# A change to a kernel

A Trainium2 kernel in raw Bass. Each change is traced through the code before it is run; then its result is given, and at the end why.

## The inputs

From the reference program:

~~~python
kernel_name = 'mk_prb_d2_jaxref_r4_c7d531'
~~~

The reference program's inputs, by name, type and shape:

~~~text
L0_attn_hidden_states: float32 [4, 1024, 256]
L0_attn_alpha: float32 [1, 1, 256]
L0_attn_fc_w: float32 [256, 256]
L0_attn_fc_b: float32 [256]
L0_attn_fc_r_w: float32 [256, 256]
L0_attn_fc_r_b: float32 [256]
L0_attn_fc_i_w: float32 [256, 256]
L0_attn_fc_i_b: float32 [256]
L0_attn_fc_gate_w: float32 [256, 256]
L0_attn_fc_gate_b: float32 [256]
L0_attn_norm_w: float32 [256]
L0_attn_norm2_w: float32 [256]
L0_attn_mlp_gate_w: float32 [768, 256]
L0_attn_mlp_gate_b: float32 [768]
L0_attn_mlp_fc_w: float32 [768, 256]
L0_attn_mlp_fc_b: float32 [768]
L0_attn_out_w: float32 [256, 768]
L0_attn_out_b: float32 [256]
L0_ffn_fast_b: float32 [16, 16]
L0_ffn_w_fc: float32 [1024, 256]
L0_ffn_w_proj: float32 [256, 1024]
L0_ffn_u: float32 [1024, 16]
L0_ffn_v: float32 [16, 256]
L0_ffn_gate: float32 []
L1_attn_norm_w: float32 [256]
L1_attn_skip_w: float32 [512, 256]
L1_attn_in_w: float32 [512, 256]
L1_attn_conv_w: float32 [512, 4]
L1_attn_conv_b: float32 [512]
L1_attn_wd1: float32 [64, 512]
L1_attn_wd2: float32 [512, 64]
L1_attn_wd2_b: float32 [512]
L1_attn_wB: float32 [16, 512]
L1_attn_wC: float32 [16, 512]
L1_attn_A_log: float32 [512, 16]
L1_attn_W_D: float32 [512]
L1_attn_out_w: float32 [256, 512]
L1_ffn_gate_w: float32 [256, 8]
L1_ffn_gate_b: float32 [8]
L1_ffn_w1: float32 [8, 256, 2048]
L1_ffn_b1: float32 [8, 2048]
L1_ffn_w2: float32 [8, 1024, 256]
L1_ffn_b2: float32 [8, 256]
~~~

## The kernel

This version passes the check below. Parts that the changes do not touch are left out, as marked.

~~~python
import math
from contextlib import ExitStack
import concourse.bass as bass
from concourse import mybir
P = 128
F32 = mybir.dt.float32
F32R = mybir.dt.float32r
BF16 = mybir.dt.bfloat16
I32 = mybir.dt.int32
U32 = mybir.dt.uint32
ALU = mybir.AluOpType
ACT = mybir.ActivationFunctionType
AX_X = mybir.AxisListType.X
NTOK = 4096
SEQ = 1024
D = 256
KD = D // P
T = 512
NCH = NTOK // T
CPS = SEQ // T
SUB = T // P
MLP = 768
KM = MLP // P
HID = 1024
KH = HID // P
# ... lines 26 to 29 left out
BANKS = 8
# ... lines 31 to 42 left out
NE = 8
TOPK = 2
FF = 1024
KF = FF // P
NJ = NTOK // P
NPICK = TOPK * NJ
S = 256
# ... lines 50 to 53 left out
EXT = 4
REC = D + EXT
FMS = 4
def layer0(nc, dram):
    for name, shape in (("rec", (NSLOT, REC)), ("ext", (P, NJ, EXT))):
        dram[name] = nc.dram_tensor("scratch_" + name, shape, F32, kind="Internal").ap()
# ... lines 60 to 66 left out
    with ExitStack() as ctx:
        def sb(name, shape, dt=F32):
            return ctx.enter_context(nc.sbuf_tensor(name, shape, dt))
        def sem(name):
            return ctx.enter_context(nc.semaphore(name))
        bank = [ctx.enter_context(nc.psum_tensor(f"bank{i}", [P, T], F32)) for i in range(BANKS)]
# ... lines 73 to 78 left out
        brow = sb("brow", [P, D])
# ... lines 80 to 92 left out
        sp = sb("sp", [P, 3, KD])
# ... lines 94 to 100 left out
        xn1 = sb("xn1", [P, SUB, D])
# ... lines 102 to 135 left out
        drained = [sem(f"drained{i}") for i in range(BANKS)]
# ... lines 137 to 151 left out
        s_ln = sem("s_ln")
# ... lines 153 to 168 left out
        def wait_filled(eng, g, c):
            b, i = place[g]
            eng.wait_ge(filled[b], c * uses + (uses + i + 1))
        def wait_drained(eng, g, c):
            b, i = place[g]
            eng.wait_ge(drained[b], c * uses + (uses + i + 1))
# ... lines 175 to 291 left out
            def decay(c):
                for k in range(KD):
                    wait_drained(act, f"R{k}", c)
                    if k == 0:
                        act.wait_ge(s_scan, (c + 1) * KD + KD)
                    act.activation(aT[:, k], rT[:, k], ACT.Exp, scale=ca[:, k:k + 1]).then_inc(s_a, 1)
# ... lines 298 to 346 left out
            def step(ins, then_wait=True):
                ins.then_inc(s_prep, 1)
                n[0] += 1
                if then_wait:
                    dve.wait_ge(s_prep, n[0])
# ... lines 352 to 495 left out
        def _(pe):
# ... lines 497 to 503 left out
            for a in range(2):
                for k in range(KD):
                    last = mm(bank[1 + a][:], inv_d[:], wabs[:, k, a], start=(k == 0), stop=(k == KD - 1))
            last.then_inc(p_prep, 1)
            wabs = abs_j.rearrange("p k (a n) -> p (k a) n", a=2)
            for k in range(KH):
                last = mm(bank[3][:, 0:D], inv_h[:], wabs[:, k], start=(k == 0), stop=(k == KH - 1))
            last.then_inc(p_prep, 1)
            pe.wait_ge(s_prep, LOWZ_STEP)
            for k in range(KD):
                for a in range(2):
                    last = mm(bank[4 + 2 * k + a][:], low_z[:, k * P:(k + 1) * P], low_u[:, a * T:(a + 1) * T],
# ... lines 516 to 519 left out
            first = order.index("XT0")
# ... lines 521 to 525 left out
            def product(g, w, cols, rhs, nk, c, ready=None):
# ... lines 527 to 532 left out
                for k in range(nk):
                    if ready is not None:
                        ready(1, k)
                    last = mm(ps(g)[:], w[0][:, k, cols], rhs[1][:, k], start=False, stop=(k == nk - 1))
                inc_filled(last, g)
            def turn(g, src, k, c):
                wait_bank(pe, g, c)
                for s in range(SUB):
                    last = pe.transpose(ps(g)[:, s * P:(s + 1) * P], src[:, s, k * P:(k + 1) * P], ident[:])
# ... lines 542 to 563 left out
            with pe.Fori(0, NCH) as c:
# ... lines 565 to 571 left out
                for m in range(KH):
                    if m == FMS:
                        wait_bank(pe, "MS", c)
                        for k in range(KD):
                            pe.wait_ge(s_sq, c * KD + (k + 1))
                            last = mm(ps("MS")[:], inv_d[:], sq[:, k], start=(k == 0), stop=(k == KD - 1))
# ... lines 578 to 585 left out
                for j in range(2):
                    wait_bank(pe, f"O{j}", c)
                    for s in (2 * j, 2 * j + 1):
                        cols = slice(s * P, (s + 1) * P)
# ... lines 590 to 597 left out
                        for m in range(KM):
                            if s == 0:
                                wait_drained(pe, f"MF{m}", c)
                            last = mm(out, mT[:, m, cols], w_o[:, m], start=False, stop=(s % 2 == 1 and m == KM - 1),
# ... lines 602 to 610 left out
                for s in range(SUB):
                    for k in range(KD):
                        if s == 0:
                            wait_drained(pe, f"N{k}", c)
                        last = mm(ps("L")[:, s * 8:(s + 1) * 8], xn1T[:, k, s * P:(s + 1) * P], gw[:, k],
# ... lines 616 to 619 left out
E_IN = 512
KE = E_IN // P
NST = 16
DR = 64
TAPS = 4
PAD = TAPS - 1
# ... lines 626 to 628 left out
for _name, _n in (("norm_w", KD), ("conv_w", KE * TAPS), ("conv_b", KE), ("dt_b", KE), ("A_log", KE * NST),
                  ("W_D", KE)):
    V1[_name] = _at
    _at += _n
NV1 = _at
def mamba(nc, dram):
    HALF = KE // 2
    NB = 5
    NA = 4
    NG = 4
    NU = 2 * NST
# ... lines 640 to 646 stand in the diff
        p = q - 1 if g[0] == "O" else q + 2 if g[:2] == "IN" else q + 1
# ... lines 648 to 653 stand in the diff
    with ExitStack() as ctx:
        def sb(name, shape, dt=F32):
            return ctx.enter_context(nc.sbuf_tensor("m_" + name, shape, dt))
        def sem(name):
            return ctx.enter_context(nc.semaphore("m_" + name))
        y = ctx.enter_context(nc.psum_tensor("m_y", [P, HALF, T], F32))
        da = [ctx.enter_context(nc.psum_tensor(f"m_da{i}", [P, T], F32)) for i in range(NA)]
        cb = ctx.enter_context(nc.psum_tensor("m_cb", [P, T], F32))
        rb = ctx.enter_context(nc.psum_tensor("m_rb", [P, T], F32))
        dram["held"] = ExitStack()
        first = dram["held"].enter_context(nc.sbuf_tensor("m_first", [P, KE * (PAD + 2 * T) + 2 * KD * E_IN], F32))
        w_first = dram["held"].enter_context(nc.semaphore("m_w_first"))
        dram["first"], dram["w_first"] = first, w_first
        xpad = first[:, 0:KE * (PAD + 2 * T)].rearrange("p (e t) -> p e t", e=KE)
        w_si = first[:, KE * (PAD + 2 * T):].rearrange("p (k n) -> p k n", k=KD)
# ... lines 669 to 671 left out
        w_dt = sb("w_dt", [DR, E_IN])
# ... lines 673 to 677 left out
        xr = sb("xr", [P, KD, T])
        xres = xr[:].rearrange("p k t -> p (k t)").rearrange("p (s d) -> p s d", d=D)
        spare = sb("spare", [P, 4, KE, T])
        cv, ez, w, lw = spare[:, 1], spare[:, 1], spare[:, 2], spare[:, 3]
        y1 = [[spare[:, 0, 0:HALF], spare[:, 0, HALF:KE]], [sb("y1", [P, HALF, T])[:]] * 2]
        bcr = spare[DR:DR + 2 * NST, 1, KE - 1]
        pk = spare[:, 2:4]
        xs = [sb(f"xs{h}", [P, KE, T]) for h in range(2)]
        sk = [sb(f"sk{h}", [P, KE, T]) for h in range(2)]
        dl = [sb(f"dl{h}", [P, KE, T]) for h in range(2)]
        ux = [sb(f"ux{h}", [P, KE, T]) for h in range(2)]
        drb = sb("drb", [DR + 2 * NST, T])
        dr = drb[0:DR]
        brow = drb[DR:DR + 2 * NST]
        bc3 = [sb(f"bc3{h}", [3 * 2 * NST, T], BF16) for h in range(2)]
        bc2 = spare[DR:DR + 2 * NST, 1, KE - 2].bitcast(BF16)[:, 0:T]
        diag = sb("diag", [P, KE, P])
        bb = sb("bb", [P, 2, NG, T])
        work = sb("work", [P, NB + 4, HALF, T])
        bx, hc = work[:, 0:NB], work[:, NB:NB + 4]
        rows = sb("rows", [P, 2, REC])
        hh = sb("hh", [P, 2, HALF, T])
        mo = sb("mo", [P, 2, D])
# ... lines 701 to 706 stand in the diff
            n = math.prod(shape[1:])
            at = used[0]
            used[0] += n
            assert used[0] <= plan.shape[1]
            flat = plan[0:shape[0], at:at + n]
            if dt is not F32:
                flat = flat.bitcast(dt)
            names = "abc"[:len(shape) - 1]
            return flat.rearrange(f"p ({' '.join(names)}) -> p {' '.join(names)}", **dict(zip(names, shape[1:])))
        lg, m8, i8 = part([P, NJ, NE]), part([P, NJ, 8]), part([P, NJ, 8], U32)
        pick, oh, wts, ex = part([P, TOPK, NJ]), part([P, NPICK, NE]), part([P, TOPK, NJ]), part([P, 3, NJ])
        upper, ones, io_e, io_m, io_t = part([P, P]), part([P, P]), part([P, NE]), part([P, TMAX]), part([1, NT])
        tot, incl, cmp = part([P, NE, NPICK]), part([P, NE, NPICK]), part([P, NE, TMAX])
        nt, tend, base, dstf = part([P, NE]), part([P, NE]), part([P, NE]), part([P, NPICK])
        before, cmpt, texf, tex = part([P, NPICK, NE]), part([1, NT, NE]), part([1, NT]), part([1, NT], I32)
        ext = part([P, NJ, EXT])
# ... lines 723 to 728 stand in the diff
        b_in = [sem(f"b_in{i}") for i in range(2)]
        rows_in, picks_out = [sem(f"rows_in{i}") for i in range(2)], [sem(f"picks_out{i}") for i in range(2)]
        s_id, s_sel, s_pad, s_prep, s_A = sem("s_id"), sem("s_sel"), sem("s_pad"), sem("s_prep"), sem("s_A")
        filled, drained = sem("filled"), sem("drained")
        s_xp, s_pk, s_sum, s_cv, s_silu = sem("s_xp"), sem("s_pk"), sem("s_sum"), sem("s_cv"), sem("s_silu")
        s_row, s_ez, s_ln, s_wm, s_c, s_lw, s_dl, s_ux = (sem("s_row"), sem("s_ez"), sem("s_ln"), sem("s_wm"), sem("s_c"),
# ... lines 735 to 737 left out
        s_y1, s_diag, s_hi, s_res, s_mid, s_low = (sem("s_y1"), sem("s_diag"), sem("s_hi"), sem("s_res"), sem("s_mid"),
                                                   sem("s_low"))
        block = ctx.enter_context(nc.Block())
        def wait_filled(eng, g, p):
            eng.wait_ge(filled, turn[g, p] + 1)
        def wait_drained(eng, g, p):
            eng.wait_ge(drained, turn[g, p] + 1)
        def conv_w(e, k):
            at = V1["conv_w"] + e * TAPS + k
            return vec[:, at:at + 1]
        def column(name, e):
            return vec[:, V1[name] + e:V1[name] + e + 1]
        def region(p, e):
            at = PAD + (p % 2) * T
            return xpad[:, e, at:at + T]
        w_loads = [(w_x[:, :, 0:DR], dram["w_x"][:, :, 2 * NST:2 * NST + DR]),
                   (w_x[:, :, DR:DR + 2 * NST], dram["w_x"][:, :, 0:2 * NST]), (w_dt[:], dram["w_dt"]),
                   (w_out[:], dram["w_out"])]
        @block.sync
        def _(sp):
            sp.dma_start(lg, dram["logits"]).then_inc(lg_in, 16)
            sp.dma_start(vec[:], dram["vec1"]).then_inc(vec_in, 16)
            sp.dma_start(w_si, dram["w_si"]).then_inc(w_si_in, 16)
# ... lines 761 to 771 stand in the diff
                wait_filled(sp, "SK3", p - 1)
                sp.dma_start(xr[:], dram["xrT"][p * P:(p + 1) * P]).then_inc(xr_in, 16)
            def load_res(p):
                if p + 2 < NCH:
                    wait_filled(sp, "SK3", p + 2)
                if p > 0:
                    wait_filled(sp, "O1", p - 1)
                sp.dma_start(xres, dram["x1p"][p * T:(p + 1) * T, :].rearrange("(s p) d -> p s d", p=P)).then_inc(res_in, 16)
            def store_b(p):
                sp.wait_ge(s_row, p + 1)
                sp.dma_start(bT[p], brow[0:NST]).then_inc(b_out, 16)
            def load_b(G):
                p, j = G // 8, G % 4
                if p >= NCH:
                    return
                if G % 8 == 0:
                    sp.wait_ge(b_out, 16 * (p + 1))
                if G >= 2:
                    sp.wait_ge(s_bx, (G - 1) * NG)
                src = bT[p:p + 1, j * NG:(j + 1) * NG, :].to_broadcast([P, NG, T])
                sp.dma_start(bb[:, G % 2], src).then_inc(b_in[G % 2], 16)
            def store_rows(p, j):
# ... lines 794 to 815 stand in the diff
                load_b(8 * q + 2)
                load_b(8 * q + 3)
                more_rows(32 * q + 0)
                if q > 0:
                    load_res(q - 1)
                load_b(8 * q + 4)
# ... lines 822 to 824 left out
                if q + 2 < NCH:
                    if q > 0:
                        wait_filled(sp, "O1", q - 1)
                    load_xr(q + 2)
# ... lines 829 to 848 left out
            at = T + NTOK - T
            sp.dma_start(dram["mo"][at:at + 2 * P, :].rearrange("(s p) d -> p s d", p=P), mo[:]).then_inc(mo_out, 16)
            wait_drained(sp, "O1", NCH - 1)
            at = T + NTOK - 2 * P
            sp.dma_start(dram["mo"][at:at + 2 * P, :].rearrange("(s p) d -> p s d", p=P), mo2).then_inc(mo_out, 16)
            sp.wait_ge(mo_out, 32 * NCH)
        @block.gpsimd
        def _(pool):
            identity(pool, ident, s_id)
            pool.memset(sel[:], 0.0).then_inc(s_sel, 1)
            for k in range(3):
                pool.wait_ge(s_sel, k + 1)
                pool.affine_select(out=sel[:], in_=sel[:], compare_op=ALU.not_equal, fill=1.0, base=-(2 * NST * k + NST),
                                   pattern=[[-1, NST]], channel_multiplier=1).then_inc(s_sel, 1)
            pool.memset(xpad[:, :, 0:PAD], 0.0).then_inc(s_pad, 1)
            pool.memset(ones, 1.0).then_inc(s_c0, 1)
            pool.wait_ge(s_c0, 1)
            pool.affine_select(out=upper, in_=ones, compare_op=ALU.is_gt, fill=0.0, base=0, pattern=[[1, P]],
                               channel_multiplier=-1).then_inc(s_c0, 1)
            pool.iota(io_e, pattern=[[1, NE]], base=0, channel_multiplier=0,
                      allow_small_or_imprecise_dtypes=True).then_inc(s_c0, 1)
# ... lines 870 to 875 stand in the diff
                taps = pk[:, e % 2]
                pool.wait_ge(s_pk, (p * KE + e + 1) * TAPS)
                pool.tensor_tensor(taps[:, 0:2], taps[:, 0:2], taps[:, 2:4], ALU.add).then_inc(s_sum, 1)
                pool.wait_ge(s_sum, p * KE + e + 1)
                pool.tensor_tensor(cv[:, e], taps[:, 0], taps[:, 1], ALU.add).then_inc(s_cv, 1)
            def alone(q, n):
# ... lines 882 to 888 stand in the diff
            def times_x(p, j):
                cols = slice(HALF * j, HALF * (j + 1))
                pool.wait_ge(s_dl, 2 * p + j + 1)
                pool.wait_ge(s_silu, 2 * p + 1)
                pool.tensor_tensor(ux[p % 2][:, cols], dl[p % 2][:, cols], xs[p % 2][:, cols], ALU.mult).then_inc(s_ux, 1)
            def extra(q, n):
                p = q + 1
                if n == 2 and q >= 1:
                    times_x(q, 1)
                if p >= NCH or p < 0:
                    return
                if n in (1, 4, 7, 10):
                    conv(p, n // 3)
                if n == 17:
                    pool.wait_ge(s_row, p + 1)
                    pool.wait_ge(s_hi, p + 1)
                    alone(q, n)
                    pool.tensor_tensor(bcr, brow, bc3[p % 2][DR:DR + 2 * NST], ALU.subtract).then_inc(s_res, 1)
                    pool.wait_ge(s_res, p + 1)
                if n == 21:
                    pool.wait_ge(s_mid, 2 * p + 2)
                    alone(q, n)
                    pool.tensor_tensor(bc3[p % 2][0:2 * NST], bcr, bc2, ALU.subtract).then_inc(s_low, 1)
                    pool.wait_ge(s_low, p + 1)
                if p == 0:
                    return
                if n in (24, 29):
                    j = (n - 24) // 5
                    cols = slice(HALF * j, HALF * (j + 1))
                    pool.wait_ge(s_wm, 4 * p + 2 * j + 2)
                    pool.tensor_tensor(w[:, cols], ez[:, cols], w[:, cols], ALU.subtract).then_inc(s_c, 1)
                if n in (26, 30):
                    j = (n - 26) // 4
                    cols = slice(HALF * j, HALF * (j + 1))
                    pool.wait_ge(s_c, 2 * p + j + 1)
                    pool.wait_ge(s_ln, p + 1)
                    pool.tensor_tensor(lw[:, cols], lw[:, cols], w[:, cols], ALU.add).then_inc(s_lw, 1)
                if n in (27, 31):
                    j = (n - 27) // 4
                    cols = slice(HALF * j, HALF * (j + 1))
                    pool.wait_ge(s_lw, 2 * p + j + 1)
                    pool.tensor_tensor(dl[p % 2][:, cols], lw[:, cols], dl[p % 2][:, cols], ALU.add).then_inc(s_dl, 1)
                if n == 28:
                    times_x(p, 0)
            def inputs(u):
                q, n = u // NU, u % NU
                if n % NST == 0:
                    pool.wait_ge(s_ux, 2 * q + n // NST + 1)
# ... lines 937 to 942 stand in the diff
                slot = bb[:, (u // NG) % 2, n % NG:n % NG + 1]
                pool.tensor_tensor(bx[:, u % NB], ux[q % 2][:, cols], slot.to_broadcast([P, HALF, T]), ALU.mult).then_inc(s_bx, 1)
            for n in range(NU):
                extra(-1, n)
# ... lines 947 to 969 stand in the diff
            act.activation(A[:], vec[:, V1["A_log"]:V1["A_log"] + KE * NST], ACT.Exp).then_inc(s_prep, 1)
            act.wait_ge(s_id, 2)
            for e in range(KE):
# ... lines 973 to 979 stand in the diff
                    act.wait_ge(s_dl, 2 * p)
                if p * KE + e >= 2:
                    act.wait_ge(s_cv, p * KE + e - 1)
                at = (p % 2) * T
                for k in (0, 1) if half == 0 else (2,):
                    act.activation(pk[:, e % 2, k], xpad[:, e, at + k:at + k + T], ACT.Copy, scale=conv_w(e, k)).then_inc(s_pk, 1)
                if half == 1:
                    act.activation(pk[:, e % 2, PAD], region(p, e), ACT.Identity, scale=conv_w(e, PAD),
                                   bias=column("conv_b", e)).then_inc(s_pk, 1)
            def take_skip(p, e):
# ... lines 990 to 996 stand in the diff
                act.activation(xs[p % 2][:], cv, ACT.Silu).then_inc(s_silu, 1)
                act.activation(sk[p % 2][:], sk[p % 2][:], ACT.Silu).then_inc(s_silu, 1)
            def take_rows(p):
                wait_filled(act, "BD", p)
                if p >= 1:
                    act.wait_ge(b_out, 16 * p)
                    act.wait_ge(s_low, p)
                if p >= 2:
                    act.wait_ge(s_cb, (p - 1) * NU)
                act.activation(brow, rb[DR:DR + 2 * NST], ACT.Copy).then_inc(s_row, 1)
                act.activation(bc3[p % 2][DR:DR + 2 * NST, :], rb[DR:DR + 2 * NST], ACT.Copy).then_inc(s_hi, 1)
                act.activation(dr, rb[0:DR], ACT.Copy).then_inc(drained, 1)
            def take_rest(p):
                act.wait_ge(s_res, p + 1)
                act.activation(bc2, bcr, ACT.Copy).then_inc(s_mid, 1)
                act.wait_ge(s_mid, 2 * p + 1)
                act.activation(bc3[p % 2][2 * NST:4 * NST, :], bc2, ACT.Copy).then_inc(s_mid, 1)
            def take_step(p, e):
                wait_filled(act, f"DT{e}", p)
                if e == HALF:
                    act.wait_ge(s_low, p + 1)
                if p >= 2:
                    act.wait_ge(s_exp, (p - 1) * NU * HALF)
# ... lines 1020 to 1026 left out
            def extra(q, n):
                p, p2 = q + 1, q + 2
                if 0 <= p2 < NCH:
                    if n in (26, 28, 30):
                        take_in(p2, (n - 26) // 2)
                if 0 <= p < NCH:
                    if n == 0:
                        take_in(p, 3)
                    if n < 12 and n % 3 < 2:
                        taps(p, n // 3, n % 3)
                    if n in (2, 4, 6, 8):
                        take_skip(p, (n - 2) // 2)
                if q > 0 and n in (10, 12):
                    take_out(q - 1, (n - 10) // 2)
                if 0 <= p < NCH:
                    if n == 12:
                        silu(p)
                    if n == 16:
                        take_rows(p)
                    if n == 18:
                        take_rest(p)
                    if n in (18, 20, 22, 24):
                        take_step(p, (n - 18) // 2)
                    if n in (21, 25):
                        half = (n - 21) // 4
                        wait_drained(act, f"DT{2 * half + 1}", p)
                        both = ez[:, HALF * half:HALF * (half + 1)]
                        act.activation(both, both, ACT.Exp, scale=-1.0).then_inc(s_ez, 1)
                    if n == 25:
                        act.wait_ge(s_ez, 2 * p + 2)
                        act.activation(lw, ez, ACT.Ln, bias=1.0).then_inc(s_ln, 1)
                    if n in (22, 26):
                        half = (n - 22) // 4
                        both = slice(HALF * half, HALF * (half + 1))
                        act.wait_ge(s_ez, 2 * p + half + 1)
                        act.activation(w[:, both], ez[:, both], ACT.Identity, bias=1.0).then_inc(s_wm, 1)
                    if n in (23, 27):
                        half = (n - 23) // 4
                        both = slice(HALF * half, HALF * (half + 1))
                        act.wait_ge(s_wm, 4 * p + 2 * half + 1)
                        act.activation(w[:, both], w[:, both], ACT.Identity, bias=-1.0).then_inc(s_wm, 1)
            def decay(u, i):
                q, n = u // NU, u % NU
                if n % NST == 0 and i == 0:
                    act.wait_ge(s_dl, 2 * q + n // NST + 1)
                    act.wait_ge(s_A, 1)
                d = u * HALF + i
                if d >= NA:
                    act.wait_ge(s_scan, d - NA + 1)
                e = HALF * (n // NST) + i
                at = e * NST + n % NST
                act.activation(da[d % NA][:], dl[q % 2][:, e], ACT.Exp, scale=A[:, at:at + 1]).then_inc(s_exp, 1)
            def keep(u):
                q, n = u // NU, u % NU
                if q % 2 == 0:
                    act.wait_ge(s_scan, (u + 1) * HALF)
                    if q >= 2:
                        act.wait_ge(s_scan, (u - NU + 1) * HALF)
# ... lines 1085 to 1101 stand in the diff
                keep(u)
                if u + 2 < STEPS:
                    decay(u + 2, 1)
                extra(u // NU, u % NU)
            take_out(NCH - 1, 0)
            wait_filled(act, "O1", NCH - 1)
            act.activation(mo2, da[0][:].rearrange("p (s d) -> p s d", s=2), ACT.Copy).then_inc(drained, 1)
        @block.vector
        def _(dve):
            done = [0]
            def step(ins, wait=True):
                ins.then_inc(s_d, 1)
                done[0] += 1
                if wait:
                    dve.wait_ge(s_d, done[0])
# ... lines 1117 to 1128 left out
            dve.wait_ge(s_d, NJ)
            for j in range(NJ):
                step(dve.max_index(i8[:, j], m8[:, j], lg[:, j]), False)
            step(dve.tensor_tensor(ex[:, 0], m8[:, :, 1], m8[:, :, 0], ALU.subtract))
            step(dve.tensor_copy(pick, i8[:, :, 0:TOPK].rearrange("p j k -> p k j")))
            dve.wait_ge(s_c0, 6)
            picks = pick.rearrange("p k (j o) -> p (k j) o", o=1).to_broadcast([P, NPICK, NE])
            step(dve.tensor_tensor(oh, picks, over(io_e, NPICK), ALU.is_equal))
            dve.wait_ge(s_ex, 1)
            step(dve.tensor_scalar(ex[:, 2], ex[:, 1], 1.0, None, ALU.add))
            step(dve.reciprocal(wts[:, 0], ex[:, 2]))
            step(dve.tensor_tensor(wts[:, 1], ex[:, 1], wts[:, 0], ALU.mult))
            step(dve.tensor_copy(ext[:, :, 1], wts[:, 1]), False)
# ... lines 1142 to 1147 stand in the diff
                step(dve.tensor_tensor_scan(incl[:, e], onesrow, tot[:, e], 0.0, ALU.mult, ALU.add), False)
            dve.wait_ge(s_d, done[0])
            step(dve.tensor_tensor(cmp, over(io_m, NE), incl[:, :, NPICK - 1:NPICK].to_broadcast([P, NE, TMAX]), ALU.is_lt))
            step(dve.tensor_reduce(nt, cmp, AX_X, ALU.add))
            step(dve.tensor_tensor_scan(tend, ones[:, 0:NE], nt, 0.0, ALU.mult, ALU.add))
            step(dve.tensor_tensor(base, tend, nt, ALU.subtract))
            step(dve.tensor_scalar(base, base, float(S), None, ALU.mult))
            step(dve.tensor_tensor(incl, incl, tot, ALU.subtract))
            step(dve.tensor_tensor(before, ps_before.rearrange("p (a e) -> p a e", e=NE),
                                   incl.rearrange("p e a -> p a e"), ALU.add))
            step(dve.tensor_tensor(before, before, over(base, NPICK), ALU.add))
            step(dve.tensor_tensor(before, before, oh, ALU.mult))
            step(dve.tensor_reduce(dstf, before, AX_X, ALU.add))
            step(dve.tensor_copy(dst[:], dstf))
            step(dve.tensor_tensor(cmpt, io_t.rearrange("p (t o) -> p t o", o=1).to_broadcast([1, NT, NE]),
                                   over(tend[0:1, :], NT), ALU.is_ge))
# ... lines 1164 to 1176 stand in the diff
                dve.wait_ge(s_dl, j + 1)
                dve.wait_ge(s_silu, 1)
                dve.tensor_tensor(ux[0][:, cols], dl[0][:, cols], xs[0][:, cols], ALU.mult).then_inc(s_ux, 1)
            def finish(p, j):
                u = p * NU + (j + 1) * NST
                dve.wait_ge(s_y, u)
                if p >= 2 - j:
                    wait_filled(dve, "O1", p - 2 + j)
                dve.wait_ge(s_silu, 2 * p + 2)
                dve.tensor_tensor(y1[j][p % 2], y[:], sk[p % 2][:, HALF * j:HALF * (j + 1)], ALU.mult).then_inc(s_y1, 1)
            for u in range(STEPS):
                q, n = u // NU, u % NU
# ... lines 1189 to 1192 left out
                if u >= 2 and ((u - 2) // NU) % 2 == 0:
                    dve.wait_ge(s_carry, (u - 2) // NU // 2 * NU + (u - 2) % NU + 1)
                for i in range(HALF):
# ... lines 1196 to 1198 left out
                    dve.tensor_tensor_scan(hh[:, u % 2, i], da[d % NA][:], bx[:, u % NB, i],
                                           0.0 if q % 2 == 0 else carry[:, n % NST, e:e + 1], ALU.mult, ALU.add).then_inc(s_scan, 1)
                dve.wait_ge(s_cb, u + 1)
                dve.wait_ge(s_scan, (u + 1) * HALF)
# ... lines 1203 to 1206 left out
                dve.tensor_tensor(hc[:, u % 4], hh[:, u % 2],
                                  cb[:].rearrange("p (o t) -> p o t", o=1).to_broadcast([P, HALF, T]), ALU.mult).then_inc(s_hc, 1)
# ... lines 1209 to 1213 left out
        @block.tensor
        def _(pe):
            mm = pe.matmul
            pe.wait_ge(w_si_in, 16)
            pe.wait_ge(s_prep, 1 + KD)
            pe.wait_ge(s_id, 2)
            pe.wait_ge(s_sel, 4)
# ... lines 1221 to 1245 stand in the diff
                    pe.wait_ge(res_in, 16 * (p + 1))
                    for s in (2 * j, 2 * j + 1):
                        at = slice((s % 2) * D, (s % 2 + 1) * D)
                        mm(to[:, at], ident[:], xres[:, s], start=(s % 2 == 0), stop=False, skip_group_check=True)
                        for e in range(KE):
                            last = mm(to[:, at], y1[e // HALF][p % 2][:, e % HALF, s * P:(s + 1) * P], w_out[:, e],
                                      start=False, stop=(e == KE - 1 and s % 2 == 1), skip_group_check=True)
                last.then_inc(filled, 1)
            def pieces(q, n):
                if n in ahead:
                    p = chunk_of(ahead[n], q)
                    if p is not None:
                        piece(ahead[n], p)
            def spread(u):
                q, n = u // NU, u % NU
                if n == 0:
                    pe.wait_ge(s_low, q + 1)
                    pe.wait_ge(s_hi, q + 1)
                    pe.wait_ge(s_mid, 2 * q + 2)
                if u >= 1:
                    pe.wait_ge(s_hc, u)
                at = n % NST
# ... lines 1268 to 1278 left out
            for u in range(STEPS):
# ... lines 1280 to 1291 left out
                for i in range(HALF):
                    last = mm(y[:, i], ident[:], hc[:, u % 4, i], start=False, stop=(n % NST == NST - 1))
# ... lines 1294 to 1299 left out
D_STEPS = 2 * NJ + 3 + 6 + 1 + NE + 15
PAIRS = KF // 2
SPLITS = 2 * PAIRS
def experts(nc, dram):
    with ExitStack() as ctx:
        def sb(name, shape, dt=F32):
            return ctx.enter_context(nc.sbuf_tensor("e_" + name, shape, dt))
        def sem(name):
            return ctx.enter_context(nc.semaphore("e_" + name))
        NS = S // P
        HR = 4
        TURN_AT, ROWS_AT = 2, 4
        turned = [ctx.enter_context(nc.psum_tensor(f"e_turned{i}", [P, KD, S], F32)) for i in range(2)]
        hbank = [ctx.enter_context(nc.psum_tensor(f"e_h{i}", [P, 2, S], F32)) for i in range(HR)]
        obank = [ctx.enter_context(nc.psum_tensor(f"e_o{i}", [P, NS, D], F32)) for i in range(2)]
        ident = sb("ident", [P, P])
        tex = sb("tex", [1, NT], I32)
        first, w_first = dram["first"], dram["w_first"]
# ... lines 1318 to 1333 left out
        texb_in, s_texf, s_place, s_share, s_w, s_yw = (sem("texb_in"), sem("texf"), sem("place"), sem("share"), sem("w"),
# ... lines 1335 to 1341 left out
        s_turn, s_xT, s_h, s_sg, s_ac, s_o, s_y = (sem("turn"), sem("xT"), sem("h"), sem("sg"), sem("ac"), sem("o"),
                                                   sem("y"))
# ... lines 1344 to 1392 left out
        def _(sp):
# ... lines 1394 to 1399 left out
            def load_rows(t, i):
                sp.wait_ge(s_turn, t + 1)
                sp.wait_ge(s_w, t + 1)
                sp.dma_start(xg[i][:], dram["rec"][bass.ds(t * S, S), :].rearrange("(s p) d -> p s d", p=P)).then_inc(x_in[i], 16)
# ... lines 1404 to 1445 left out
        def _(act):
# ... lines 1447 to 1461 left out
            def tile(t, g, i, follows):
                act.wait_ge(b1_in[i], g * 16 + 16)
                for m in range(KF):
                    act.wait_ge(s_h, t * KF + (H0 + m + 1))
                    act.wait_ge(s_ac, t * KF + (AC0 + m - 1))
                    act.activation(sg[:, m % 2], hbank[m % HR][:, 1], ACT.Silu,
                                   bias=b1[i][:, KF + m:KF + m + 1]).then_inc(s_sg, 1)
# ... lines 1469 to 1481 left out
        def _(dve):
# ... lines 1483 to 1493 left out
            def low(t, i, mm):
# ... lines 1495 to 1497 left out
                both = slice(2 * mm, 2 * mm + 2)
# ... lines 1499 to 1538 left out
        def _(pe):
            mm = pe.matmul
            pe.wait_ge(s_id, 2)
            def turn(t, g, i):
# ... lines 1543 to 1545 left out
                for k in range(KD):
                    for s in range(NS):
                        last = pe.transpose(turned[i][:, k, s * P:(s + 1) * P], xg[i][:, s, k * P:(k + 1) * P], ident[:])
                last.then_inc(s_turn, 1)
            def first(t, i, m):
# ... lines 1551 to 1553 left out
                for j in range(2):
                    cols = slice(j * FF + m * P, j * FF + (m + 1) * P)
                    for k in range(KD):
                        for p, (w, x) in enumerate(((w1h, xTh), (w1h, xTl), (w1l, xTh))):
                            last = mm(hbank[m % HR][:, j], w[i][:, k, cols], x[i][:, k],
# ... lines 1559 to 1631 left out
    dram = {n: nc.dram_tensor("in_" + n, v.shape, F32, kind="ExternalInput").ap() for n, v in arrays.items()}
# ... lines 1633 to 1637 left out
    dram = dict(dram)
# ... lines 1639 to 1642 left out
        dram[name] = nc.dram_tensor("scratch_" + name, shape, dt, kind="Internal").ap()
# ... lines 1644 to 1648 left out
~~~

## The check

Each version is built for the chip and then run in the instruction-level simulator with its race detector on. The run must end, and the outputs must be finite and agree with the reference within bounds. A version can fail by a data race, a semaphore race, a deadlock, NaN or inf, wrong values, a read of memory that it has not written, or a refusal by the build. The simulator fills memory that was never written with NaN and refuses most reads of bytes that still belong to an earlier tile.

## Change 1, to the kernel above

~~~diff
--- before.py
+++ after.py
@@ -640,7 +640,8 @@
     STEPS = NCH * NU
     C0 = DR + NST
     AHEAD = 3
-    PRE = 14
+    PRE = 8
+    JPRE = PRE // TOPK
     ahead = {2 * k: g for k, g in enumerate(("SK0", "SK1", "SK2", "SK3", "O0", "O1", None, "BD", "DT0", "DT1", "DT2", "DT3",
                                              "IN0", "IN1", "IN2", "IN3")) if g}
     def chunk_of(g, q):
@@ -648,6 +649,7 @@
         return p if 0 <= p < NCH else None
     slots = [(-2, n) for n in range(24, NU)] + [(q, n) for q in range(-1, NCH) for n in range(NU)]
     order = [(ahead[n], chunk_of(ahead[n], q)) for q, n in slots if n in ahead and chunk_of(ahead[n], q) is not None]
+    store_at = [u for u in range(STEPS) if u % 9 in (2, 6)]
     order += [("O0", NCH - 1), ("O1", NCH - 1)]
     turn = {key: k for k, key in enumerate(order)}
     bT = nc.dram_tensor("scratch_bT", (NCH, NST, T), F32, kind="Internal").ap()
@@ -701,6 +703,7 @@
         mo2 = hh[:, 0, 0].rearrange("p (s d) -> p s d", d=D)
         dst = sb("dst", [P, NPICK], I32)
         carry = sb("carry", [P, NST, KE])
+        rows_pre = work[:, NB - 2:NB].rearrange("p a b t -> p (a b t)")[:, 0:JPRE * REC].rearrange("p (j d) -> p j d", d=REC)
         plan = hc.rearrange("p a b t -> p (a b t)")
         used = [0]
         def part(shape, dt=F32):
@@ -723,6 +726,8 @@
         onesrow = ones[:, 0:NPICK]
         ps_before, ps_total = y[:, 0], y[:, 1]
         res_in = sem("res_in")
+        pre_in, s_place, pre_out = sem("pre_in"), sem("s_place"), sem("pre_out")
+        s_part, s_dr, s_ln0, s_relu = sem("s_part"), sem("s_dr"), sem("s_ln0"), sem("s_relu")
         vec_in, w_si_in = sem("vec_in"), sem("w_si_in")
         lg_in, s_c0, s_d, s_ex, s_mm, s_out = sem("lg_in"), sem("c0"), sem("d"), sem("ex"), sem("mm"), sem("plan_out")
         w_in, xr_in, mo_out, b_out = sem("w_in"), sem("xr_in"), sem("mo_out"), sem("b_out")
@@ -761,11 +766,11 @@
             sp.dma_start(xr[:], dram["xrT"][0:P]).then_inc(xr_in, 16)
             for tile, src in w_loads:
                 sp.dma_start(tile, src).then_inc(w_in, 16)
+            sp.dma_start(rows_pre[:, :, 0:D],
+                         dram["xn1"][0:JPRE * P, :].rearrange("(j p) d -> p j d", p=P)).then_inc(pre_in, 16)
             def load_rows(j):
-                if j >= NJ:
-                    return
-                if j >= 2:
-                    sp.wait_ge(picks_out[j % 2], 16 * TOPK * (j // 2))
+                if j >= JPRE + 2:
+                    sp.wait_ge(picks_out[j % 2], 16 * TOPK * ((j - JPRE) // 2))
                 sp.dma_start(rows[:, j % 2, 0:D], dram["xn1"][j * P:(j + 1) * P, :]).then_inc(rows_in[j % 2], 16)
                 sp.dma_start(rows[:, j % 2, D:REC], dram["ext"][:, j, :]).then_inc(rows_in[j % 2], 16)
             def load_xr(p):
@@ -794,22 +799,20 @@
                 wait_drained(sp, f"O{j}", p)
                 at = T + p * T + 2 * j * P
                 sp.dma_start(dram["mo"][at:at + 2 * P, :].rearrange("(s p) d -> p s d", p=P), mo[:]).then_inc(mo_out, 16)
-            sp.wait_ge(s_d, D_STEPS)
+            load_xr(1)
+            store_b(0)
+            load_b(0)
+            load_b(1)
+            sp.wait_ge(s_d, D_STEPS + 1)
             sp.dma_start(dram["ext"], ext).then_inc(s_out, 16)
             sp.dma_start(dram["tex"], tex).then_inc(s_out, 16)
             sp.wait_ge(s_out, 32)
             sp.dma_start(tex0[:], dram["tex"][0:1, 0:1]).then_inc(tex0_in, 16)
-            load_rows(0)
-            load_rows(1)
-            load_xr(1)
-            store_b(0)
-            load_b(0)
-            load_b(1)
-            for j in range(2, PRE // TOPK + 1):
-                load_rows(j)
+            load_rows(JPRE)
+            load_rows(JPRE + 1)
             def more_rows(at):
-                for j in range(PRE // TOPK + 1, NJ):
-                    first = 5 * (TOPK * j - PRE) + 2
+                for j in range(JPRE + 2, NJ):
+                    first = store_at[TOPK * j - PRE]
                     if at + 8 <= first < at + 16:
                         load_rows(j)
             for q in range(NCH):
@@ -870,6 +873,7 @@
             pool.iota(io_m, pattern=[[S, TMAX]], base=0, channel_multiplier=0,
                       allow_small_or_imprecise_dtypes=True).then_inc(s_c0, 1)
             pool.iota(ext[:, :, 0].bitcast(I32), pattern=[[P, NJ]], base=T, channel_multiplier=1).then_inc(s_c0, 1)
+            pool.iota(rows_pre[:, :, D].bitcast(I32), pattern=[[P, JPRE]], base=T, channel_multiplier=1).then_inc(s_place, 1)
             pool.iota(io_t, pattern=[[1, NT]], base=0, channel_multiplier=0,
                       allow_small_or_imprecise_dtypes=True).then_inc(s_c0, 1)
             def conv(p, e):
@@ -882,7 +886,8 @@
                 pool.wait_ge(s_cv, (q + 2) * KE)
                 if q >= 0:
                     pool.wait_ge(s_bx, min(q * NU + n + AHEAD + 1, STEPS))
-                    stores = [a // TOPK % 2 for a in range(PRE + (q * NU + n + 3) // 5)]
+                    pool.wait_ge(pre_out, 16 * PRE)
+                    stores = [a // TOPK % 2 for a in range(PRE, PRE + sum(v <= q * NU + n for v in store_at)) if a < NPICK]
                     for i in range(2):
                         if i in stores:
                             pool.wait_ge(picks_out[i], 16 * stores.count(i))
@@ -937,6 +942,8 @@
                 if n % NG == 0:
                     G = u // NG
                     pool.wait_ge(b_in[G % 2], 16 * (G // 2 + 1))
+                if u == NB - 2:
+                    pool.wait_ge(pre_out, 16 * PRE)
                 if u >= NB:
                     pool.wait_ge(s_scan, (u - NB + 1) * HALF)
                 cols = slice(HALF * (n // NST), HALF * (n // NST + 1))
@@ -947,23 +954,26 @@
             def spread_rows(a):
                 j, k = a // TOPK, a % TOPK
                 if k == 0:
-                    pool.wait_ge(rows_in[j % 2], 32 * (j // 2 + 1))
+                    pool.wait_ge(rows_in[j % 2], 32 * ((j - JPRE) // 2 + 1))
                 at = k * NJ + j
                 pool.indirect_dma_start(dram["rec"][:, :], bass.IndirectOffsetOnAxis(ap=dst[:, at:at + 1], axis=0),
                                         rows[:, j % 2, :], None).then_inc(picks_out[j % 2], 16)
-            pool.wait_ge(s_d, D_STEPS)
+            pool.wait_ge(s_d, D_STEPS + 1)
+            pool.wait_ge(pre_in, 16)
             for a in range(PRE):
-                spread_rows(a)
+                j, at = a // TOPK, a % TOPK * NJ + a // TOPK
+                pool.indirect_dma_start(dram["rec"][:, :], bass.IndirectOffsetOnAxis(ap=dst[:, at:at + 1], axis=0),
+                                        rows_pre[:, j, :], None).then_inc(pre_out, 16)
             for u in range(AHEAD):
                 inputs(u)
             for u in range(STEPS):
                 if u + AHEAD < STEPS:
                     inputs(u + AHEAD)
-                if u % 5 == 2 and PRE + u // 5 < NPICK:
-                    spread_rows(PRE + u // 5)
+                if u in store_at and PRE + store_at.index(u) < NPICK:
+                    spread_rows(PRE + store_at.index(u))
                 extra(u // NU, u % NU)
             for i in range(2):
-                pool.wait_ge(picks_out[i], 16 * NPICK // 2)
+                pool.wait_ge(picks_out[i], 16 * (NPICK - PRE) // 2)
         @block.scalar
         def _(act):
             act.wait_ge(vec_in, 16)
@@ -973,7 +983,7 @@
                 act.activation(diag[:, e], ident[:], ACT.Copy, scale=column("W_D", e)).then_inc(s_diag, 1)
             def take_in(p, e):
                 wait_filled(act, f"IN{e}", p)
-                act.activation(region(p, e), rb[:], ACT.Copy).then_inc(drained, 1)
+                act.activation(region(p, e), (da[e] if p == 0 else rb)[:], ACT.Copy).then_inc(drained, 1)
             def taps(p, e, half):
                 wait_drained(act, f"IN{e}", p)
                 if p >= 1:
@@ -990,7 +1000,7 @@
                 wait_filled(act, f"SK{e}", p)
                 if p >= 2:
                     act.wait_ge(s_y1, 2 * (p - 1))
-                act.activation(sk[p % 2][:, e], rb[:], ACT.Copy).then_inc(drained, 1)
+                act.activation(sk[p % 2][:, e], (cb if p == 0 and e % 2 else rb)[:], ACT.Copy).then_inc(drained, 1)
             def silu(p):
                 act.wait_ge(s_cv, (p + 1) * KE)
                 wait_drained(act, "SK3", p)
@@ -1085,17 +1095,57 @@
                     j = n // NST
                     act.activation(carry[:, n % NST, HALF * j:HALF * (j + 1)], hh[:, u % 2, :, T - 1], ACT.Copy).then_inc(s_carry, 1)
             act.wait_ge(s_pad, 1)
-            for q, n in slots[:8 + NU]:
-                if (q, n) == (-1, 27):
-                    extra(q, n)
-                    for u in range(2):
-                        decay(u, 0)
-                        decay(u, 1)
-                    continue
-                extra(q, n)
-                if (q, n) == (-2, 28):
+            def silu_part(e, signal):
+                act.wait_ge(s_cv, e + 1)
+                act.activation(xs[0][:, e], cv[:, e], ACT.Silu).then_inc(signal, 1)
+            def distance(e):
+                wait_filled(act, f"DT{e}", 0)
+                if e == HALF:
+                    act.wait_ge(s_low, 1)
+                act.activation(ez[:, e], da[e][:], ACT.Abs, bias=column("dt_b", e)).then_inc(drained, 2 if e == 0 else 1)
+            def smaller(j):
+                wait_drained(act, f"DT{HALF * j + 1}", 0)
+                both = ez[:, HALF * j:HALF * (j + 1)]
+                act.activation(both, both, ACT.Exp, scale=-1.0).then_inc(s_ez, 1)
+            for e in range(KE):
+                take_in(0, e)
+                taps(0, e, 0)
+                taps(0, e, 1)
+                if e == 0:
                     act.wait_ge(s_d, 2 * NJ + 1)
                     act.activation(ex[:, 1], ex[:, 0], ACT.Exp).then_inc(s_ex, 1)
+            take_skip(0, 0)
+            for e in range(1, KE):
+                take_skip(0, e)
+                silu_part(e - 1, s_part)
+            silu_part(KE - 1, s_silu)
+            wait_drained(act, "SK3", 0)
+            act.activation(sk[0][:], sk[0][:], ACT.Silu).then_inc(s_silu, 1)
+            wait_filled(act, "BD", 0)
+            act.activation(dr, rb[0:DR], ACT.Copy).then_inc(s_dr, 1)
+            act.activation(brow, rb[DR:DR + 2 * NST], ACT.Copy).then_inc(s_row, 1)
+            act.activation(bc3[0][DR:DR + 2 * NST, :], rb[DR:DR + 2 * NST], ACT.Copy).then_inc(s_hi, 1)
+            act.wait_ge(s_res, 1)
+            act.activation(bc2, bcr, ACT.Copy).then_inc(s_mid, 1)
+            act.wait_ge(s_mid, 1)
+            act.wait_ge(s_hi, 1)
+            act.activation(bc3[0][2 * NST:4 * NST, :], bc2, ACT.Copy).then_inc(s_mid, 1)
+            distance(0)
+            distance(1)
+            smaller(0)
+            distance(2)
+            distance(3)
+            smaller(1)
+            for j, signal in ((0, s_ln0), (1, s_ln)):
+                both = slice(HALF * j, HALF * (j + 1))
+                act.wait_ge(s_ez, j + 1)
+                act.activation(lw[:, both], ez[:, both], ACT.Ln, bias=1.0).then_inc(signal, 1)
+            take_in(1, 0)
+            for u in range(2):
+                decay(u, 0)
+                decay(u, 1)
+            take_in(1, 1)
+            take_in(1, 2)
             for u in range(STEPS):
                 if u + 2 < STEPS:
                     decay(u + 2, 0)
@@ -1142,6 +1192,8 @@
             step(dve.tensor_tensor(ext[:, :, 2], wts[:, 0], wts[:, 1], ALU.subtract), False)
             step(dve.tensor_copy(ext[:, :, 3], pick[:, 0]), False)
             dve.wait_ge(s_d, done[0])
+            dve.wait_ge(s_place, 1)
+            step(dve.tensor_copy(rows_pre[:, :, D + 1:REC], ext[:, 0:JPRE, 1:EXT]), False)
             dve.wait_ge(s_mm, 2)
             step(dve.tensor_copy(tot, ps_total.rearrange("p (a e) -> p e a", e=NE)))
             for e in range(NE):
@@ -1164,13 +1216,26 @@
             step(dve.tensor_reduce(texf, cmpt, AX_X, ALU.add))
             step(dve.tensor_scalar(texf, texf, float(NE - 1), None, ALU.min))
             step(dve.tensor_copy(tex, texf))
-            assert done[0] == D_STEPS, done[0]
+            assert done[0] == D_STEPS + 1, done[0]
             for j in range(2):
                 cols = slice(HALF * j, HALF * (j + 1))
+                for e in (HALF * j, HALF * j + 1):
+                    wait_drained(dve, f"DT{e}", 0)
+                    dve.tensor_scalar(dl[0][:, e], da[e][:], column("dt_b", e), 0.0, ALU.add, ALU.max).then_inc(s_relu, 1)
+                dve.wait_ge(s_ez, j + 1)
+                dve.tensor_scalar(w[:, cols], ez[:, cols], 1.0, None, ALU.add).then_inc(s_wm, 1)
+                dve.wait_ge(s_wm, 2 * j + 1)
+                dve.tensor_scalar(w[:, cols], w[:, cols], -1.0, None, ALU.add).then_inc(s_wm, 1)
                 dve.wait_ge(s_wm, 2 * j + 2)
                 dve.tensor_tensor(w[:, cols], ez[:, cols], w[:, cols], ALU.subtract).then_inc(s_c, 1)
+            dve.wait_ge(s_relu, KE)
+            for j in range(2):
+                cols = slice(HALF * j, HALF * (j + 1))
                 dve.wait_ge(s_c, j + 1)
-                dve.wait_ge(s_ln, 1)
+                if j == 0:
+                    dve.wait_ge(s_ln0, 1)
+                else:
+                    dve.wait_ge(s_ln, 1)
                 dve.tensor_tensor(lw[:, cols], lw[:, cols], w[:, cols], ALU.add).then_inc(s_lw, 1)
                 dve.wait_ge(s_lw, j + 1)
                 dve.tensor_tensor(dl[0][:, cols], lw[:, cols], dl[0][:, cols], ALU.add).then_inc(s_dl, 1)
@@ -1221,25 +1286,36 @@
             pe.wait_ge(s_diag, KE)
             def piece(g, p):
                 to = da[0] if (g, p) == ("O1", NCH - 1) else rb
-                if turn[g, p] > 0 and to is rb:
+                if p == 0 and g in ("SK2", "SK3", "BD"):
+                    wait_drained(pe, {"SK2": "SK0", "SK3": "SK1", "BD": "SK2"}[g], 0)
+                elif (p > 0 or g[0] == "O") and to is rb:
                     pe.wait_ge(drained, turn[g, p])
                 if g[:2] in ("IN", "SK"):
                     e = int(g[2:])
                     if g == "IN0":
                         pe.wait_ge(xr_in, p * 16 + 16)
                     col = (E_IN if g[:2] == "IN" else 0) + e * P
+                    to = da[e] if (g[:2], p) == ("IN", 0) else cb if p == 0 and g in ("SK1", "SK3") else rb
                     for k in range(KD):
-                        last = mm(rb[:], w_si[:, k, col:col + P], xr[:, k], start=(k == 0), stop=(k == KD - 1))
+                        last = mm(to[:], w_si[:, k, col:col + P], xr[:, k], start=(k == 0), stop=(k == KD - 1))
                 elif g == "BD":
                     if p == 0:
                         pe.wait_ge(w_in, 16 * len(w_loads))
-                    pe.wait_ge(s_silu, 2 * p + 1)
+                    if p > 0:
+                        pe.wait_ge(s_silu, 2 * p + 1)
                     for e in range(KE):
+                        if p == 0 and e < KE - 1:
+                            pe.wait_ge(s_part, e + 1)
+                        elif p == 0:
+                            pe.wait_ge(s_silu, 1)
                         last = mm(rb[0:DR + 2 * NST, :], w_x[:, e], xs[p % 2][:, e], start=(e == 0), stop=(e == KE - 1))
                 elif g[:2] == "DT":
                     e = int(g[2:])
-                    wait_drained(pe, "BD", p)
-                    last = mm(rb[:], w_dt[:, e * P:(e + 1) * P], dr, start=True, stop=True)
+                    if p == 0:
+                        pe.wait_ge(s_dr, 1)
+                    else:
+                        wait_drained(pe, "BD", p)
+                    last = mm((da[e] if p == 0 else rb)[:], w_dt[:, e * P:(e + 1) * P], dr, start=True, stop=True)
                 else:
                     j = int(g[1:])
                     pe.wait_ge(s_y1, 2 * p + 2)
~~~

### Trace

1. The hunks in order.
- Constants: `PRE` 14→8, `JPRE`=4, and `store_at`, the steps with u%9 in (2,6).
- `rows_pre` in `work[:, 3:5]`, and new semaphores.
- SP: one early load into `rows_pre`. `load_rows` is renumbered. `load_xr(1)`, `store_b(0)`, `load_b(0)` and `load_b(1)` move ahead of the `ext`/`tex` stores.
- Pool: an iota into `rows_pre`, the counts in `alone`, a wait at u==3, first scatters on `pre_out`, a new schedule and a new final wait.
- ACT: `take_in` and `take_skip` read da/cb at p=0, and the prologue is written out.
- DVE: a copy into `rows_pre`, relu into `dl[0]`, and w on DVE.
- PE: chunk 0 uses da, cb and rb with fewer waits.

2. Size of `rows_pre`. Two bx slots hold 2·2·512 = 2048 floats and the view takes 4·260 = 1040. It adds no allocation. Columns 0:256 come from the DMA (`pre_in`), column 256 from iota (`s_place`), and 257:260 from the DVE copy of `ext[:, 0:4, 1:4]`. Pool waits `s_d` ≥ D_STEPS+1 and `pre_in` ≥ 16 before the scatters. Token ids are p+128j+T in both iotas, so the records match.

3. When are slots 3 and 4 overwritten? `inputs(3)` first waits `pre_out` ≥ 128, which is all eight DMAs, and `inputs(4)` follows. The full sum is waited for, so no partial DMA count can satisfy it.

4. Store schedule. `store_at` is 2, 6, 11, 15, 20, ..., 249, 254. STEPS is 256, giving 57 entries. NPICK−PRE = 56 are needed, the last at u=249. `load_rows(6)` waits `picks_out[0]` ≥ 32, from a=8,9 at u=2,6. Its first use is `store_at[4]`=20, so it is loaded at at=8. j=31 uses index 54, in range. `rows_in` for j=4 is 32 and for j=6 is 64. The final wait is 16·56//2 = 448 per parity, 28 DMAs each. `alone` counts stores with v ≤ u, and the store at u is issued before `extra`. At q=0, n=17, the stores at 2, 6, 11 and 15 give two per parity, which matches.

5. Can SP deadlock in its new order? `load_xr(1)` needs SK3(0), and `store_b(0)` needs `s_row`. These come from PE and ACT work whose loads (`w_in`, `xr_in`) are already issued. ACT's wait `s_d` ≥ 2·NJ+1 is met by DVE from the logits. Nothing visible there waits for the `ext` store. For `more_rows`, the j−2 stores lie about 13 steps before `first`, while `load_b` waits run ahead of them, so no cycle appears.

6. Counts on `drained`. Turns: IN 0–3, SK 4–7, BD 8, DT 9–12, IN0(1) 13. ACT gives 1–4, then 5–8, and `distance(0)` adds 2 to reach 10; then 11, 12, 13. `wait_drained(dve, "DT0")` needs 10, `smaller(1)` needs 13, and IN0(1) waits 13. The counts agree. The Trainium skill lists compute semaphores as incrementing by 1, and the printed code has no earlier compute increment of 2. It gives no refusal for one, so some doubt stays.

7. PSUM at p=0. IN goes to da[0..3] and SK0/SK2 to rb. SK1/SK3 go to cb and BD to rb. SK2 waits SK0 drained (5), SK3 waits 6 and BD waits 7. DT writes da[e] after `s_dr`. ACT had already waited for each `take_in` inside `taps`, so da is free. DVE reads da[e] only after ACT's `distance(e)` drained. No two engines share a bank at once.
- Could `decay(1, 0)` overwrite da[2] before DVE's relu? `decay(0,0)` waits `s_dl` ≥ 1, and DVE waits `s_relu` ≥ KE before any `s_dl`. That closes it.
- rb readers before IN0(1): the `s_row` read is covered through Pool's `s_res`, `s_hi` by a direct wait, and `s_dr` through PE.
- cb before `spread(0)`: ACT waited for SK3 before producing the `s_mid` chain, and PE waits for that.

8. Aliases in `spare`. ez is cv, bcr lies in cv[3] and bc2 in cv[2]. BD waits `s_part` 1..3 and `s_silu` 1, so every cv read is finished before `s_row` lets Pool write bcr. `distance(2)` waits `s_low`, which follows Pool's reads of bcr and bc2; Pool had waited `s_mid` ≥ 2. w and lw overlay pk, whose last reads precede `s_cv` = 4. Chunk 1's taps wait `s_dl` ≥ 2, after all ez, w and lw use.

9. DVE's new part. `s_wm` goes 1,2 then 3,4, with waits on each; ACT's next wait is 5 at p=1. `column("dt_b", e)` is [P,1] fp32. vec's load was waited for by ACT, and DVE inherits that through `drained`. Max(x+b,0) plus ln(1+exp(−|x+b|)) is softplus. The add of the corrected residual reads w and lw behind `s_c`, `s_ln0` and `s_ln`.

10. What went with the removed ACT loop? `extra(-2..-1)` gave IN0..2 of chunk 1, now explicit; IN3(1) stays at `extra(0,0)`. The decays for u=0,1 are kept. IN2(1) waits `drained` 15, given by `take_in(1,1)`.

11. The moved `ext` and `tex` stores. Both live in `plan`, which is hc. Up to `cmpt` the parts take roughly 3900 floats, so `tex` and `ext` fall in hc slot 3, beyond 3072. Formerly SP waited `s_out` ≥ 32 before `load_b(0)`, so `b_in` ordered every hc write after the stores. Now `b_in` for u=0..7 precedes them. `inputs(3)` waits only `pre_out`, and the `rows_in` wait at u=2 comes after it in Pool's order. So the hc write at u=3 has no printed edge from `s_out`. The lines directly before that write (1203 to 1206) are left out and would hold any `s_out` wait, along with the hc reuse wait. In time, the stores are issued as soon as `s_d` is complete, while DVE still has the softplus chain and four steps ahead. The printed lines therefore show a missing edge only if the gap holds no such wait; this stays undecided and cannot be counted as certain.

12. Weighing. Counts, aliases, banks and semaphore totals close. The riskiest new accesses are `rows_pre` over bx, closed by `pool.wait_ge(pre_out, 16 * PRE)` at u == NB − 2, and relu's read of da, closed by `wait_drained(dve, f"DT{e}", 0)` against ACT's `distance(e)` and by ACT's wait on `s_dl` against the decays. The remaining doubt is a race between the `ext` store and hc slot 3, resting on omitted lines; after it comes the increment of 2. A pass is the forecast, with a data race the main alternative.

Verdict before the run: it passes the check (chance of passing: 64 in 100).

### Result

The version passed the check.

## Why change 1 passed

A near version failed with a data race:

~~~text
PsumBankConflict: PSUM bank conflict (core 0): Activation READ(m_da0) and the earlier DVE READ(m_da0) both use PSUM bank 2, partitions 0-31, and nothing orders them: the earlier instruction is DVE instruction #848 and engine Activation is only synchronized with DVE instructions through #816.
[cut]
~~~

From that version to this one:

~~~diff
--- before.py
+++ after.py
@@ -1221,5 +1221,5 @@
                 cols = slice(HALF * j, HALF * (j + 1))
                 for e in (HALF * j, HALF * j + 1):
-                    wait_filled(dve, f"DT{e}", 0)
+                    wait_drained(dve, f"DT{e}", 0)
                     dve.tensor_scalar(dl[0][:, e], da[e][:], column("dt_b", e), 0.0, ALU.add, ALU.max).then_inc(s_relu, 1)
                 dve.wait_ge(s_ez, j + 1)
@@ -1289,5 +1289,5 @@
                 if p == 0 and g in ("SK2", "SK3", "BD"):
                     wait_drained(pe, {"SK2": "SK0", "SK3": "SK1", "BD": "SK2"}[g], 0)
-                elif p > 0 and to is rb:
+                elif (p > 0 or g[0] == "O") and to is rb:
                     pe.wait_ge(drained, turn[g, p])
                 if g[:2] in ("IN", "SK"):
~~~

The easiest place to break is chunk 0's DT pieces. They now leave their sums in `da[e]`, and two engines read each bank: ACT's Abs in `distance(e)` and DVE's relu into `dl[0][:, e]`. For their data, both reads need only that PE has filled the bank.

The near version waited with `wait_filled(dve, f"DT{e}", 0)`, which lets the two reads overlap. The message names that pair's bank and engines: Activation READ and DVE READ of `m_da0`, bank 2. The two instructions are likely Abs and relu for e=0.

This version has `wait_drained(dve, f"DT{e}", 0)`. DT0 has turn 9, so DVE waits for 10. The Abs supplies it: `drained` stands at 8 and `distance(0)` adds 2, one of them for BD, whose `dr` copy signals `s_dr` instead. DT1 to DT3 then give 11, 12 and 13.

The rule comes from the message and from the Trainium skill's PSUM page: two engines in one bank and quadrant collide, two reads included.

The other changed line restores `(p > 0 or g[0] == "O")`. O0 of chunk 0 has turn 34 and overwrites `rb`, so PE waits `drained` ≥ 34, after ACT's copy of SK3 of chunk 2. The printed message stops before that pair; its failure is not run.

On a chip. No chip run of this version is shown, and a pass in the simulator leaves that open.

The trace in hindsight. The forecast was right. Step 7 decided it: DVE reads `da[e]` "only after ACT's `distance(e)` drained", with step 6's counts 10 to 13 behind it.

Step 4's numbers recount correctly. Step 5 says the j−2 stores lie "about 13 steps before `first`"; the gap is 14, as from `store_at[1]`=6 to `store_at[4]`=20.

No step examined the `g[0] == "O"` clause that guards `rb`, so that risk was left open.

Step 11 rested on left-out lines; the pass shows the simulator found no unordered pair there, without showing which line orders it. Its timing remark was wrong: the `ext` and `tex` stores are not issued as soon as `s_d` is complete, because SP must first pass `store_b(0)`, which waits for `s_row`, and `load_b(0)`, which waits for `b_out`. Step 6's doubt is settled for build and simulator only: an increment of 2 is accepted.

To carry over. When a PSUM result gains a second reader on another engine in the same bank and quadrant, check that one of the two reads is ordered after the other, as here by this reader's wait for the first reader's signal, and not just after the matmul, and recount that semaphore wherever one of its increments was moved to another.
